# A change to a kernel

A Trainium2 kernel in raw Bass. Each change is traced through the code before it is run; then its result is given, and at the end why.

## The inputs

From the reference program:

~~~python
kernel_name = 'mk_vit_tower_cls_d2_tok_img768_r4_a4e19a'
~~~

The reference program's inputs, by name, type and shape:

~~~text
x: float32 [16, 3, 128, 128]
cls_tok: float32 [1, 1, 192]
L0_tok_ln1_g: float32 [768]
L0_tok_ln1_b: float32 [768]
L0_tok_W: float32 [768, 192]
L0_tok_b: float32 [192]
L0_tok_ln2_g: float32 [192]
L0_tok_ln2_b: float32 [192]
L0_attn_Wq: float32 [192, 192]
L0_attn_Wk: float32 [192, 192]
L0_attn_Wv: float32 [192, 192]
L0_attn_Wo: float32 [192, 192]
L0_ffn_attn_q: float32 [4, 192, 768]
L0_ffn_attn_k: float32 [4, 192, 768]
L0_ffn_attn_v: float32 [4, 192, 768]
L0_ffn_attn_o: float32 [4, 768, 192]
L0_ffn_ffn_wi: float32 [4, 192, 768]
L0_ffn_ffn_wo: float32 [4, 768, 192]
L0_ffn_ln1: float32 [4, 192]
L0_ffn_ln2: float32 [4, 192]
L0_ffn_ln_f: float32 [192]
L0_ffn_rel_emb: float32 [32, 12]
L0_ffn_gate_w: float32 [2, 192, 8]
L0_ffn_moe_w1: float32 [2, 8, 192, 768]
L0_ffn_moe_w2: float32 [2, 8, 768, 192]
L1_attn_sc_token: float32 [1, 196, 192]
L1_attn_W_qkv: float32 [192, 576]
L1_attn_W_proj: float32 [192, 192]
L1_attn_b_proj: float32 [192]
L1_ffn_w_fc_sh: float32 [192, 192]
L1_ffn_w_proj_sh: float32 [192, 192]
L1_ffn_w1: float32 [8, 192, 192]
L1_ffn_w2: float32 [8, 192, 192]
L1_ffn_router_w: float32 [8, 192]
L1_ffn_balance_bias: float32 [8]
~~~

## The kernel

This version passes the check below. Parts that the changes do not touch are left out, as marked.

~~~python
import numpy as np
import concourse.bass as bass
from concourse import mybir
from contextlib import ExitStack
F32 = mybir.dt.float32
U32 = mybir.dt.uint32
ALU = mybir.AluOpType
ACT = mybir.ActivationFunctionType
AX = mybir.AxisListType
ds = bass.ds
IMAGES, SIDE, PATCH, COLORS = 16, 8, 16, 3
D, DP = 192, 96
N = SIDE * SIDE + 1
GI = 4
G = IMAGES // GI
T = GI * N
HEADS, DH, DK = 12, 16, 64
F = 768
FC = F // 128
E = 8
SC = 196
SCH = SC // 2
HB = 6
NBUCKETS, MAX_DISTANCE = 32, 128
def bucket_one_hot():
    rel = np.arange(N - 1, -N, -1)
    nb, exact = NBUCKETS // 2, NBUCKETS // 4
    n = np.abs(rel)
    scale = np.float32(np.log(MAX_DISTANCE / exact))
    large = exact + (np.log(np.maximum(n, 1).astype(np.float32) / np.float32(exact)) / scale
                     * np.float32(nb - exact)).astype(np.int32)
    bucket = (rel > 0) * nb + np.where(n < exact, n, np.minimum(large, nb - 1))
    return (np.arange(NBUCKETS)[:, None] == bucket[None, :]).astype(np.float32)
class Count:
    LEAD = 4
    def __init__(self, sem, per):
        self.sem, self.per = sem, per
    def at(self, step, n):
        return (step + self.LEAD) * self.per + n
def vit_tower(nc, a, out):
    ctx = ExitStack()
    with ctx:
        def sb(name, shape, dt=F32):
            return ctx.enter_context(nc.sbuf_tensor(name, shape, dt))
        def ps(name, shape):
            return ctx.enter_context(nc.psum_tensor(name, shape, F32))
        counts = {}
        def count(name, engine, per=1):
            c = Count(ctx.enter_context(nc.semaphore(name)), per)
            counts.setdefault(engine, []).append(c)
            return c
        def sem(name):
            return ctx.enter_context(nc.semaphore(name))
        hT = sb("hT", [DP, 2, IMAGES * N])
        uT = sb("uT", [DP, 2, IMAGES * N])
# ... lines 56 to 73 left out
        P = sb("P", [128, GI, HEADS * N])
        PT = sb("PT", [128, 2, HEADS * N])
        hid = sb("hid", [128, 2, FC, T])
        sqg = sb("sqg", [DP, 2, T])
        sq1 = sb("sq1", [DP, 2, T])
        rn = sb("rn", [DP, T])
        biasq = sb("biasq", [N, HEADS * N])
        ident = sb("ident", [128, 128])
        ones = sb("ones", [DP, DP])
        eps5 = sb("eps5", [128, 1])
# ... lines 84 to 101 left out
        def part(p, *shape):
            n = int(np.prod(shape))
            x = moe[0:p, at[0]:at[0] + n]
            at[0] += n
            assert at[0] <= E * (2 * F + FC * D)
            names = "abcd"[:len(shape)]
            return x.rearrange(f"p ({' '.join(names)}) -> p {' '.join(names)}",
                               **dict(zip(names, shape))) if len(shape) > 1 else x
        X = part(128, COLORS * PATCH, SIDE * PATCH)
# ... lines 111 to 125 left out
        onehot = part(NBUCKETS, 2 * N - 1)
        rel = part(NBUCKETS, HEADS)
        tq = part(DP, 2, 3 * 128)
        tk = part(DP, 2, 3 * 128)
        tv = part(DP, 2, D)
        to = part(DP, 2, D)
        tmask = part(N, N)
        at[0] = 0
        lq = part(DP, 2, 3 * 128)
        lk = part(DP, 2, 3 * 128)
        lv = part(DP, 2, D)
        lp = part(DP, 2, D)
        scT = part(DP, 2, SC)
        ksc = part(128, 4, 3, SC)
        vsc = part(SCH, 2, D)
        bpr = part(DP, 2)
        PL = part(N, 2, HEADS, N + SC)
        PTo = part(128, HEADS, N)
        PTs = part(SCH, HEADS, 2, N)
        m_up = wq, wk, wv, wi
        fup = part(DP, E + 1, 2, D)
        fdn = part(DP, E + 1, 2, D)
        rtr = part(DP, 2, E)
        q3 = qT[:, 0:3, :]
        kz = hid[:, :, :, :].rearrange("p a (b j) t -> p (a b) j t", b=2)
        va = v[:, :, 0:4 * 64].rearrange("p i (a x) -> p i a x", a=4)
        yc = kT[0:N, 3:5, 0:D]
        cT = xn2
        xg = xn1
        pq = ps("pq", [128, 4, 512])
        pa = [pq[:, 0, :], pq[:, 1, :]]
        pb = [pq[:, 2, :], pq[:, 3, :]]
        py = ps("py", [128, 2, 512])
        pnc = ps("pnc", [128, 2, 512])
        pn, pc = pnc[:, 0, :], pnc[:, 1, :]
        pv_taylor = [pq[0:N, 2 * b:2 * b + 2, :].rearrange("p b x -> p (b x)") for b in range(2)]
        pv_shared = pnc[0:N, :, :].rearrange("p b x -> p (b x)")
        ctx_at = 256
        JOBS = [("q", j) for j in range(FC)] + [("k", j) for j in range(FC)]
        JOBS += [("v", i, s) for i in range(GI) for s in range(2)]
        JOBS += [("s", i, s) for i in range(GI) for s in range(2)]
        for i in range(GI):
            JOBS += [("pt", i, 0), ("pt", i, 1)]
            if i:
                JOBS += [("pv", i - 1)]
        JOBS += [("pv", GI - 1), ("o", 0), ("o", 1)]
        def place(h, starts):
            return h % starts * (HEADS // starts) + h // starts
        def by_dve(job):
            return job[0] in "so" or (job[0] == "pt" and job[2] == 1)
        NJ = len(JOBS)
        NJD = sum(by_dve(j) for j in JOBS)
        job_at = {j: k for k, j in enumerate(JOBS)}
        A2 = job_at[("pt", 0, 0)]
        assert A2 % 2 == 0 and (NJ - A2) % 4 == 2
        def bank(k):
            return pq[:, (k - A2) % 4, :] if k >= A2 else pa[k % 2]
        s_const = sem("s_const")
        s_c2 = sem("s_c2")
        s_held = sem("s_held")
        s_in = sem("s_in")
        s_tw = sem("s_tw")
        s_aw = sem("s_aw")
        s_lw = sem("s_lw")
        s_out = sem("s_out")
        l_mean = count("l_mean", "tensor")
        l_xc = count("l_xc", "vector")
        l_sq = count("l_sq", "gpsimd")
        l_var = count("l_var", "tensor")
        l_sd = count("l_sd", "scalar")
        l_inv = count("l_inv", "vector")
        l_done = count("l_done", "vector")
        t_st = sem("t_st")
        t_sd = sem("t_sd")
        t_rs = sem("t_rs")
        t_dch = sem("t_dch")
        t_xn = count("t_xn", "vector")
        t_tr = count("t_tr", "tensor", 2)
        t_ev = count("t_ev", "scalar", 6)
        t_y = count("t_y", "tensor")
        t_ych = count("t_ych", "vector", 4)
        t_ysd = count("t_ysd", "scalar")
        t_yn = count("t_yn", "vector")
        t_yt = count("t_yt", "tensor")
        t_h = count("t_h", "vector")
        t_cls = sem("t_cls")
        t_bias = sem("t_bias")
        t_bev = sem("t_bev")
        a_xg = count("a_xg", "vector")
        a_qk = count("a_qk", "tensor", 6)
        a_qkv = count("a_qkv", "scalar", 6 + GI)
        a_v = count("a_v", "tensor", GI)
# ... lines 218 to 229 left out
        w_m = sem("w_m")
        n_sq = count("n_sq", "gpsimd", 2)
        n_ms = count("n_ms", "tensor", 2)
        n_sd = count("n_sd", "scalar", 2)
# ... lines 234 to 243 left out
        p_inv = count("p_inv", "vector", GI)
        p_nrm = count("p_nrm", "gpsimd", GI)
        y_done = count("y_done", "tensor")
        y_used = count("y_used", "vector")
# ... lines 248 to 295 left out
        def credits(eng, name):
            for c in counts.get(name, []):
                eng.sem_inc(c.sem, c.LEAD * c.per)
        def wait(eng, c, step, n):
            eng.wait_ge(c.sem, c.at(step, n))
        def grp(x, g):
            return x[:, :, ds(g * T, T)]
        def over(x, n):
            return x.unsqueeze(1).broadcast_to([x.shape[0], n, x.shape[1]])
        def norms_before1(t):
            return n_ms.at(0, 0) + (t * 2 - 1 if not (isinstance(t, int) and t == 0) else 0)
        def norms_before2(t):
            return n_ms.at(0, 0) + t * 2 + 2
# ... lines 309 to 326 left out
        def _(sp):
# ... lines 328 to 352 left out
            def row(name, i):
                return a[name][ds(i, 1), :, :].rearrange("l (c p) n -> p (l c) n", c=2)
            def row128(name, i):
                return a[name][ds(i, 1), :, :].rearrange("l (j p) n -> p (l j) n", p=128)
# ... lines 357 to 391 left out
            for g in range(G):
                wait(sp, r_res, g, 1)
                for c in range(2):
                    sp.dma_start(out[c * DP:(c + 1) * DP, g * T:(g + 1) * T], hT[:, c, g * T:(g + 1) * T]).then_inc(s_out, 16)
            sp.wait_ge(s_out, 16 * 2 * G)
        TW = 16 * 14
        CONSTS = 21
        LW = 16 * (4 + 4 + 2 + 2 * E + 1)
        @block.gpsimd
        def _(pool):
            credits(pool, "gpsimd")
            for w in (tq, tk):
                pool.memset(w, 0.0).then_inc(s_const, 1)
            pool.memset(onec[:, :], 1.0).then_inc(s_const, 1)
            pool.memset(slots[:, :], 0.0).then_inc(s_const, 1)
            pool.memset(P[:, :, :], 0.0).then_inc(s_const, 1)
            pool.memset(PT[:, :, :], 0.0).then_inc(s_const, 1)
            pool.memset(ones[:, :], 1.0 / D).then_inc(s_const, 1)
            pool.memset(eps5[:, :], 1e-5).then_inc(s_const, 1)
            pool.memset(eps6[:, :], 1e-6).then_inc(s_const, 1)
            pool.memset(ident[:, :], 0.0).then_inc(s_const, 1)
            pool.memset(sel[:, :, :], 0.0).then_inc(s_const, 1)
            pool.memset(tmask, 0.5).then_inc(s_const, 1)
            pool.memset(v[:, :, :], 1.0).then_inc(s_const, 1)
            pool.iota(iot[:, :, :], [[0, GI], [1, E]], base=0, channel_multiplier=0,
                      allow_small_or_imprecise_dtypes=True).then_inc(s_const, 1)
            pool.wait_ge(s_const, 14)
            for s in range(4):
                pool.memset(slots[32 * s:32 * s + 32, s:s + 1], 1.0).then_inc(s_const, 1)
            pool.wait_ge(s_const, 18)
            pool.affine_select(out=ident[:, :], in_=ident[:, :], compare_op=ALU.not_equal, fill=1.0,
                               base=0, pattern=[[-1, 128]], channel_multiplier=1).then_inc(s_const, 1)
            pool.affine_select(out=sel[:, :, :], in_=sel[:, :, :], compare_op=ALU.not_equal, fill=1.0,
                               base=0, pattern=[[-1, E], [0, 128]], channel_multiplier=1).then_inc(s_const, 1)
            pool.affine_select(out=tmask, in_=tmask, compare_op=ALU.is_gt, fill=1.0,
                               base=0, pattern=[[-1, N]], channel_multiplier=1).then_inc(s_const, 1)
            def ln_block(k):
                with pool.Fori(0, G) as g:
                    wait(pool, l_xc, k * G + g, 1)
                    pool.tensor_tensor(sqg[:, :, :], xg[:, :, :], xg[:, :, :], ALU.mult).then_inc(l_sq.sem, 1)
            ln_block(0)
            ln_block(1)
            def n1(t):
                wait(pool, y_used, t - G, 1)
                pool.wait_ge(n_ms.sem, norms_before1(t))
                u = grp(uT, t % G)
                pool.tensor_tensor(sq1[:, :, :], u, u, ALU.mult).then_inc(n_sq.sem, 1)
            def a2(t, g):
                pass
            def a1n2(layer, t, tb, gb, kind):
                if tb is not None:
                    wait(pool, j_dve, tb, NJD)
                    pool.wait_ge(n_ms.sem, norms_before2(tb))
                    pool.tensor_tensor(sqg[:, :, :], grp(uT, gb), grp(uT, gb), ALU.mult).then_inc(n_sq.sem, 1)
                if t is not None and tb is not None:
                    n1(t + 1)
                if t is not None:
                    def norm(i):
                        wait(pool, p_inv, t, i + 1)
                        pi = P[0:N, i, :].rearrange("p (h k) -> p h k", h=HEADS)
                        pool.tensor_tensor(pi, pi, sm[:, i, :].unsqueeze(2).broadcast_to([N, HEADS, N]),
                                           ALU.mult).then_inc(p_nrm.sem, 1)
                    for i in range(GI):
                        norm(i)
            def b(kind, pair, layer, t, m, g, ta):
                pass
            wait(pool, l_done, 2 * G - 1, 1)
            t5_layers(pool, n1, a2, a1n2, b)
            with pool.Fori(0, G) as g:
                wait(pool, y_used, 4 * G - 1, 1)
                wait(pool, f_ms, g - 1, 1)
                pool.tensor_tensor(sqg[:, :, :], grp(uT, g), grp(uT, g), ALU.mult).then_inc(f_sq.sem, 1)
            wait(pool, y_done, 4 * G - 1, 1)
            for w in (lq, lk, PTo):
                pool.memset(w, 0.0).then_inc(s_c2, 1)
            ln_block(2)
            ln_block(3)
            with pool.Fori(0, G) as g:
                for e in range(E + 1):
                    hb = hid[0:DP, e % 2, 0:2, :]
                    h2 = hid[0:DP, e % 2, 2:4, :]
                    if e == 0:
                        wait(pool, r_act, g, 2)
                        wait(pool, r_dn, g - 1, E + 1)
                        pool.tensor_tensor(h2, hb, hb, ALU.mult).then_inc(r_sqr.sem, 1)
                    else:
                        wait(pool, r_mul, g, e)
                        pool.tensor_tensor(h2, hb, h2, ALU.mult).then_inc(r_sqr.sem, 1)
        @block.scalar
        def _(act):
            credits(act, "scalar")
            act.wait_ge(s_const, CONSTS)
            act.wait_ge(t_st, SIDE)
            act.activation(rs1, mv1[:, :, 1], ACT.Sqrt, bias=eps5[:, :]).then_inc(t_sd, 1)
            act.wait_ge(s_tw, TW)
            with act.Fori(0, SIDE // 2) as it:
                for par in range(2):
                    w = it * 2 + par
                    for half in range(2):
                        wait(act, t_tr, w, half + 1)
                        if half == 0:
                            wait(act, t_y, w - 2, 1)
                        for c in range(COLORS):
                            act.activation(xt[:, par, half * 3 + c, :], pa[half][:, c * 128:(c + 1) * 128],
                                           ACT.Identity, scale=gb1[:, 0, half, c:c + 1],
                                           bias=gb1[:, 1, half, c:c + 1]).then_inc(t_ev.sem, 1)
                    wait(act, t_ych, w, 3)
                    act.activation(rs2[:, par:par + 1], mv2[:, par, 1:2], ACT.Sqrt, bias=eps5[:, :]).then_inc(t_ysd.sem, 1)
            def ln_block(k):
                with act.Fori(0, G) as g:
                    wait(act, l_var, k * G + g, 1)
                    act.activation(rn[:, :], pn[0:DP, 0:T], ACT.Sqrt, bias=eps5[0:DP, :]).then_inc(l_sd.sem, 1)
            ln_block(0)
            with act.Fori(0, G) as g:
                for j in range(6):
                    wait(act, a_qk, g, j + 1)
                    if j == 0:
                        wait(act, a_s, g - 1, GI)
                    if j < 3:
                        last = act.activation(q3[:, j, :], pa[j % 2][:, 0:T], ACT.Copy)
                    else:
                        for s in range(4):
                            last = act.activation(kz[:, s, j - 3, :], pa[j % 2][:, 0:T], ACT.Copy, scale=slots[:, s:s + 1])
                    last.then_inc(a_qkv.sem, 1)
                for i in range(GI):
                    wait(act, a_v, g, i + 1)
                    act.activation(va[0:N, i, :, 0:3 * DH], pb[i % 2][0:N, 0:D].rearrange("p (a x) -> p a x", a=4),
                                   ACT.Copy).then_inc(a_qkv.sem, 1)
                for i in range(GI):
                    wait(act, a_s, g, i + 1)
                    act.activation(P[0:N, i, :].rearrange("p (b x) -> p b x", b=4), pq[0:N, :, 0:3 * N], ACT.Square,
                                   scale=0.25, bias=onec[0:N, :]).then_inc(a_sqr.sem, 1)
                for i in range(GI):
                    wait(act, a_yt, g, i + 1)
                    act.activation(cT[:, :, i * N:(i + 1) * N], pc[0:DP, 0:2 * N].rearrange("p (c n) -> p c n", c=2),
                                   ACT.Copy).then_inc(a_ct.sem, 1)
            ln_block(1)
            def n1(t):
                act.wait_ge(n_ms.sem, norms_before1(t) + 1)
                act.activation(rn[:, :], pn[0:DP, 0:T], ACT.Sqrt, bias=eps6[0:DP, :]).then_inc(n_sd.sem, 1)
            def empty(t, job, dst, src, **kw):
                wait(act, j_full, t, job_at[job] + 1)
                act.activation(dst, src, ACT.Copy).then_inc(j_act.sem, 1)
            def a2(t, g):
                for k in range(A2, NJ):
                    job = JOBS[k]
                    if by_dve(job):
                        continue
                    i = job[1]
                    if job[0] == "pt":
                        empty(t, job, PT[0:N, i % 2, 0:HB * N], bank(k)[0:N, 0:HB * N])
                    else:
                        empty(t, job, ctxT[:, :, i * N:(i + 1) * N],
                              bank(k)[:, 0:HB * N].rearrange("p (j n) -> p j n", j=FC))
            def relus(t, ks, kind, m):
                for k in ks:
                    if k == 0:
                        wait(act, y_done, t - 1, 1)
                    wait(act, u_full[kind], m, k + 1)
                    act.activation(hid[:, 0, k, :], pb[k % 2][:, 0:T], ACT.Relu).then_inc(h_act[kind].sem, 1)
            def a1n2(layer, t, tb, gb, kind):
                if t is not None:
# ... lines 554 to 556 left out
                if tb is not None:
                    act.wait_ge(n_ms.sem, norms_before2(tb) + 1)
                    act.activation(rn[:, :], pn[0:DP, 0:T], ACT.Sqrt, bias=eps6[0:DP, :]).then_inc(n_sd.sem, 1)
                if t is not None:
                    for i in range(GI):
# ... lines 562 to 564 left out
            def b(kind, pair, layer, t, m, g, ta):
# ... lines 566 to 572 left out
                if kind == 1:
                    wait(act, g_ch, m, 7)
                    act.activation(gw[:, :, 1:2], gw[:, :, 0:1], ACT.Exp).then_inc(g_exp.sem, 1)
                    for e in range(1, E + 1):
                        if e >= 2:
                            wait(act, d_done, m, e - 1)
                        for k in range(FC):
                            wait(act, u_full[1], m, e * FC + k + 1)
                            act.activation(hid[:, e % 2, k, :], pb[k % 2][:, 0:T], ACT.Gelu).then_inc(h_act[1].sem, 1)
            def exp(t, i):
                wait(act, p_sub, t, i + 1)
                act.activation(P[0:N, i, :], P[0:N, i, :], ACT.Exp).then_inc(p_exp.sem, 1)
            def a1n2_first(layer, t, tb, gb, kind):
                a1n2(layer, t, tb, gb, kind)
                if tb is None:
                    for i in range(GI):
                        exp(t, i)
            t5_layers(act, n1, a2, a1n2_first, b)
            with act.Fori(0, G) as g:
                wait(act, f_ms, g, 1)
                wait(act, f_res, g - 1, 1)
                act.activation(rn[:, :], pn[0:DP, 0:T], ACT.Sqrt, bias=eps6[0:DP, :]).then_inc(f_sd.sem, 1)
            ln_block(2)
            for j in range(3):
# ... lines 597 to 615 left out
                def exps(i, s):
                    wait(act, b_mx, g, HB * i + s + 1)
                    if s == 0:
                        wait(act, b_pt, g, HB * max(0, i - 1))
                    for h in (2 * s, 2 * s + 1):
                        last = act.activation(PL[:, i % 2, h, :], pq[0:N, h % 4, 0:N + SC], ACT.Exp, bias=mx[:, i, h:h + 1],
                                              accum_out=sm[:, i, h:h + 1])
                    last.then_inc(b_ex.sem, 1)
                def empty_ct(i):
                    wait(act, b_yt, g, i + 1)
                    act.activation(cT[:, :, i * N:(i + 1) * N], pc[0:DP, ctx_at:ctx_at + 2 * N].rearrange("p (c n) -> p c n", c=2),
                                   ACT.Copy).then_inc(b_ct.sem, 1)
# ... lines 628 to 637 left out
            with act.Fori(0, G) as g:
                wait(act, r_log, g, 1)
                act.activation(lg[:, :, :].rearrange("p i e -> p (i e)"), pn[0:N, 0:GI * E], ACT.Sigmoid).then_inc(r_sig.sem, 1)
                for e in range(E + 1):
                    wait(act, r_sqr, g, e - 1) if e >= 2 else wait(act, r_sqr, g - 1, E + 1)
                    for k in range(2):
                        wait(act, r_up, g, 2 * e + k + 1)
                        act.activation(hid[0:DP, e % 2, k, :], pb[k][0:DP, 0:T], ACT.Relu).then_inc(r_act.sem, 1)
        @block.vector
        def _(dve):
            credits(dve, "vector")
            nlink = [0]
            def link(ins, c, step, fixed=False):
                nlink[0] += 1
                ins.then_inc(c.sem, 1)
                wait(dve, c, step, nlink[0])
                if fixed:
                    dve.sem_inc(s_held, 1)
# ... lines 656 to 663 left out
            dve.wait_ge(t_sd, 1)
            dve.reciprocal(rs1, rs1).then_inc(t_rs, 1)
            dve.wait_ge(t_rs, 1)
            dve.wait_ge(s_tw, TW)
            with dve.Fori(0, SIDE // 2) as it:
                for par in range(2):
                    w = it * 2 + par
                    wait(dve, t_tr, w - 2, 2)
                    dve.tensor_scalar(xnt[:, par, :].rearrange("p (r q) -> p r q", q=PATCH),
                                      X[:, :, ds(w * PATCH, PATCH)],
                                      mv1[:, ds(w, 1), 0:1].rearrange("p a b -> p (a b)"), rs1[:, ds(w, 1)],
                                      ALU.subtract, ALU.mult).then_inc(t_xn.sem, 1)
                    nlink[0] = 0
                    wait(dve, t_y, w, 1)
# ... lines 678 to 680 left out
                    wait(dve, t_ysd, w, 1)
                    link(dve.reciprocal(rs2[:, par:par + 1], rs2[:, par:par + 1]), t_ych, w)
                    dve.tensor_scalar(ynt[:, par, :], ytk[:, par, :], mv2[:, par, 0:1], rs2[:, par:par + 1],
                                      ALU.subtract, ALU.mult).then_inc(t_yn.sem, 1)
                    wait(dve, t_yt, w, 1)
                    for c in range(2):
                        last = dve.tensor_scalar(
                            hT[:, c, :].rearrange("p (b n) -> p b n", n=N)[:, :, 1:N]
                            .rearrange("p b (h w) -> p b h w", w=SIDE)[:, :, :, ds(w, 1)]
                            .rearrange("p b h w -> p b (h w)"),
                            pn[0:DP, c * 128:(c + 1) * 128].rearrange("p (b h) -> p b h", b=IMAGES),
                            gb2[:, 0, c:c + 1], gb2[:, 1, c:c + 1], ALU.mult, ALU.add)
                    last.then_inc(t_h.sem, 1)
            for c in range(2):
                last = dve.tensor_copy(hT[:, c, 0:IMAGES * N:N], cls[:, c:c + 1].broadcast_to([DP, IMAGES]))
            last.then_inc(t_cls, 1)
            for s in range(2):
                dve.wait_ge(t_bias, s + 1)
                k0, k1 = s * 33, min(N, (s + 1) * 33)
                for b in range(2):
                    dve.tensor_copy(biasq[:, b * HB * N:(b + 1) * HB * N].rearrange("p (h k) -> p h k", h=HB)[:, :, k0:k1],
                                    pb[s][0:N, 0:(k1 - k0) * HEADS].rearrange("p (k h b) -> p b h k", b=2, h=HB)[:, b]
                                    ).then_inc(t_bev, 1)
            def ln_block(k):
                with dve.Fori(0, G) as g:
                    s = k * G + g
                    wait(dve, l_mean, s, 1)
                    wait(dve, l_done, s - 1, 1)
                    dve.tensor_tensor(xg[:, :, :], grp(hT, g), over(pn[0:DP, 0:T], 2), ALU.subtract).then_inc(l_xc.sem, 1)
                    wait(dve, l_sd, s, 1)
                    dve.reciprocal(rn[:, :], rn[:, :]).then_inc(l_inv.sem, 1)
                    wait(dve, l_inv, s, 1)
                    dve.tensor_tensor(grp(uT, g), xg[:, :, :], over(rn[:, :], 2), ALU.mult).then_inc(l_done.sem, 1)
            def own_heads(i, y, n):
                for a0 in range(0, HEADS, n):
                    last = dve.tensor_tensor(
                        yc[:, i % 2, a0 * DH:(a0 + n) * DH].rearrange("p (h d) -> p h d", h=n),
                        y[:, a0 * 64:a0 * 64 + n * (64 + DH)].rearrange("p (h x) -> p h x", x=64 + DH)[:, :, 0:DH],
                        sm[:, i, a0:a0 + n].unsqueeze(2).broadcast_to([N, n, DH]), ALU.mult)
                return last
            dve.wait_ge(t_cls, 1)
            ln_block(0)
            dve.wait_ge(s_const, CONSTS)
            with dve.Fori(0, G) as g:
                wait(dve, a_v, g - 1, GI)
                wait(dve, l_done, G - 1, 1)
                dve.tensor_copy(xg[:, :, :], grp(uT, g)).then_inc(a_xg.sem, 1)
                for i in range(GI):
                    wait(dve, a_sqr, g, i + 1)
                    p = P[0:N, i, :].rearrange("p (h n) -> p h n", h=HEADS)
                    dve.scalar_tensor_tensor(p, p, 1.0, over(tmask, HEADS), ALU.add, ALU.mult).then_inc(a_a.sem, 1)
                for i in range(GI):
                    wait(dve, a_y, g, i + 1)
                    y = pv_taylor[i % 2]
                    r = sm[:, i, :]
                    dve.reciprocal(r.unsqueeze(2), y[:, 0:HEADS * 64].rearrange("p (h x) -> p h x", x=64)[:, :, 3 * DH:3 * DH + 1]
                                   ).then_inc(a_ri.sem, 1)
                    wait(dve, a_ri, g, i + 1)
# ... lines 739 to 741 left out
                wait(dve, a_o, g, 1)
                dve.tensor_tensor(grp(hT, g), grp(hT, g), py[0:DP, :, 0:T], ALU.add).then_inc(a_res.sem, 1)
            wait(dve, a_res, G - 1, 1)
            ln_block(1)
            def norm(dst, which, g, layer, nth, signal):
                dve.wait_ge(n_sd.sem, nth)
                dve.reciprocal(rn[:, :], rn[:, :]).then_inc(n_inv.sem, 1)
                dve.wait_ge(n_inv.sem, nth)
                for c in range(2):
                    last = dve.scalar_tensor_tensor(dst[:, c, :], uT[:, c, ds(g * T, T)],
                                                    lnw[:, ds(layer, 1), which, c],
                                                    rn[:, :], ALU.mult, ALU.mult)
                last.then_inc(signal.sem, 1)
            def n1(t):
                wait(dve, j_full, t - 1, job_at[("v", GI - 1, 1)] + 1)
                norm(xn1, 0, t % G, t // G, norms_before1(t) + 1, n_x1)
            def a2(t, g):
                for i in range(GI):
                    k = job_at[("pt", i, 1)]
                    wait(dve, j_full, t, k + 1)
                    dve.tensor_copy(PT[0:N, i % 2, HB * N:], bank(k)[0:N, 0:HB * N]).then_inc(j_dve.sem, 1)
                n1(t + 1)
                for c in range(2):
                    k = job_at[("o", c)]
                    wait(dve, j_full, t, k + 1)
                    u = uT[:, c, ds(g * T, T)]
                    dve.tensor_tensor(u, u, bank(k)[0:DP, 0:T], ALU.add).then_inc(j_dve.sem, 1)
            def a1n2(layer, t, tb, gb, kind):
# ... lines 770 to 773 left out
                if t is not None:
                    def total(i):
                        wait(dve, p_exp, t, i + 1)
                        dve.reduce_sum(sm[:, i, :], P[0:N, i, :].rearrange("p (h k) -> p h k", h=HEADS), AX.X).then_inc(p_sum.sem, 1)
                        wait(dve, p_sum, t, i + 1)
                        dve.reciprocal(sm[:, i, :], sm[:, i, :]).then_inc(p_inv.sem, 1)
                    wait(dve, j_full, t - 1, NJ)
                    for i in range(GI):
# ... lines 782 to 790 left out
                        dve.tensor_tensor(pi, pi, mx[:, i, :].unsqueeze(2).broadcast_to([N, HEADS, N]),
                                          ALU.subtract).then_inc(p_sub.sem, 1)
                        if i:
                            total(i - 1)
                    total(GI - 1)
            def first_n1(t):
                if isinstance(t, int):
                    n1(t)
            def b(kind, pair, layer, t, m, g, ta):
                if kind == 1:
# ... lines 801 to 814 left out
                    wait(dve, g_cwt, m, 1)
                    dve.tensor_copy(cwT[:, :], pn[0:E, 0:T]).then_inc(g_cws.sem, 1)
                    for e in range(1, E + 1):
                        wait(dve, c_full, m, e)
                        for s in range(2):
                            wait(dve, h_act[1], m, FC * e + 3 * s + 3)
                            x = hid[:, e % 2, 3 * s:3 * s + 3, :]
                            dve.tensor_tensor(x, x, over(pc[:, 0:T], 3), ALU.mult).then_inc(h_mul.sem, 1)
                wait(dve, y_done, t, 1)
                dve.tensor_tensor(grp(uT, g), grp(uT, g), py[0:DP, :, 0:T], ALU.add).then_inc(y_used.sem, 1)
            def top2(link, src):
                for i in range(GI):
                    last = dve.max(top[:, i, :], src[:, i, :])
                link(last, fixed=True)
                for i in range(GI):
                    last = dve.max_index(idx[:, i, :], top[:, i, :], src[:, i, :])
                link(last)
                link(dve.tensor_copy(idf[:, :, :], idx[:, :, :]))
                link(dve.tensor_tensor(m1[:, :, :], iot[:, :, :], idf[:, :, 0:1].broadcast_to([N, GI, E]), ALU.is_equal))
                link(dve.tensor_tensor(m2[:, :, :], iot[:, :, :], idf[:, :, 1:2].broadcast_to([N, GI, E]), ALU.is_equal))
            dve.wait_ge(t_bev, 4)
            wait(dve, l_done, 2 * G - 1, 1)
            t5_layers(dve, first_n1, a2, a1n2, b)
            with dve.Fori(0, G) as g:
# ... lines 839 to 842 left out
                for c in range(2):
                    ins = dve.scalar_tensor_tensor(xg[:, c, :], uT[:, c, ds(g * T, T)], lnf[:, c:c + 1],
                                                   rn[:, :], ALU.mult, ALU.mult)
                    link(ins, f_ch, g)
                dve.tensor_tensor(grp(hT, g), grp(hT, g), xg[:, :, :], ALU.add).then_inc(f_res.sem, 1)
            wait(dve, f_res, G - 1, 1)
            ln_block(2)
            with dve.Fori(0, G) as g:
                wait(dve, b_v, g - 1, GI)
                wait(dve, l_done, 3 * G - 1, 1)
                dve.tensor_copy(xg[:, :, :], grp(uT, g)).then_inc(b_xg.sem, 1)
                def maxima(i, s):
                    wait(dve, b_s, g, HB * i + s + 1)
                    b = 2 * (s % 2)
                    dve.tensor_reduce(mx[:, i, 2 * s:2 * s + 2], pq[0:N, b:b + 2, 0:N + SC], AX.X, ALU.max,
                                      negate=True).then_inc(b_mx.sem, 1)
                for s in range(HB):
                    maxima(0, s)
                for i in range(GI):
# ... lines 862 to 873 left out
                    wait(dve, b_ex, g, HB * (i + 1))
                    dve.reciprocal(sm[:, i, :], sm[:, i, :]).then_inc(b_ri.sem, 1)
                    wait(dve, b_ri, g, i + 1)
                    wait(dve, b_y, g, i + 1)
# ... lines 878 to 885 left out
            with dve.Fori(0, G) as g:
                nlink[0] = 0
                wait(dve, r_dn, g - 1, E + 1)
                wait(dve, l_done, 4 * G - 1, 1)
                dve.tensor_copy(xg[:, :, :], grp(uT, g)).then_inc(r_xg.sem, 1)
                wait(dve, r_sig, g, 1)
                ch = lambda x, **kw: link(x, r_ch, g, **kw)
# ... lines 893 to 897 left out
                ch(dve.tensor_scalar(gw[:, :, 0:1], gw[:, :, 0:1], 1e-20, None, ALU.add))
                ch(dve.reciprocal(gw[:, :, 1:2], gw[:, :, 0:1]))
                assert nlink[0] == r_ch.per, nlink
                dve.tensor_tensor(cw[:, :, :], m1[:, :, :], gw[:, :, 1:2].broadcast_to([N, GI, E]), ALU.mult).then_inc(r_cw.sem, 1)
                wait(dve, r_cwt, g, 1)
                dve.tensor_copy(cwT[:, :], pn[0:E, 0:T]).then_inc(r_cws.sem, 1)
                for e in range(1, E + 1):
                    hb = hid[0:DP, e % 2, 0:2, :]
                    h2 = hid[0:DP, e % 2, 2:4, :]
                    wait(dve, r_c, g, e)
                    wait(dve, r_act, g, 2 * e + 2)
                    if e >= 2:
                        wait(dve, r_dn, g, e - 1)
                    dve.tensor_tensor(h2, hb, over(pc[0:DP, 0:T], 2), ALU.mult).then_inc(r_mul.sem, 1)
                wait(dve, r_dn, g, E + 1)
                dve.tensor_tensor(grp(hT, g), grp(hT, g), py[0:DP, :, 0:T], ALU.add).then_inc(r_res.sem, 1)
        @block.tensor
        def _(pe):
            credits(pe, "tensor")
            def mm2(dst, lhs, rhs):
                for c in range(2):
                    last = pe.matmul(dst, lhs(c), rhs(c), start=c == 0, stop=c == 1)
                return last
            pe.wait_ge(s_const, CONSTS)
            pe.wait_ge(s_tw, TW)
            with pe.Fori(0, SIDE // 2) as it:
                for par in range(2):
                    w = it * 2 + par
                    wait(pe, t_xn, w, 1)
                    for half in range(2):
                        wait(pe, t_ev, w - 1, 3 * half + 3)
                        for c in range(COLORS):
                            k = c * 256 + half * 128
                            last = pe.transpose(pa[half][:, c * 128:(c + 1) * 128], xnt[:, par, k:k + 128], ident[:, :])
                        last.then_inc(t_tr.sem, 1)
                    wait(pe, t_ev, w, 6)
                    wait(pe, t_ych, w - 1, 1)
                    for j in range(6):
                        last = pe.matmul(pb[0][:, 0:D], xt[:, par, j, :], wtok[:, j // 3, j % 3, :], start=j == 0, stop=j == 5)
                    last.then_inc(t_y.sem, 1)
                    wait(pe, t_yn, w, 1)
                    wait(pe, t_h, w - 1, 1)
                    for c in range(2):
                        last = pe.transpose(pn[0:DP, c * 128:(c + 1) * 128], ynt[:, par, c * DP:(c + 1) * DP], ident[:, :])
                    last.then_inc(t_yt.sem, 1)
            wait(pe, t_ych, SIDE - 1, 1)
            for k in range(N):
                s, kk = k // 33, k % 33
                last = pe.matmul(pb[s][0:N, kk * HEADS:(kk + 1) * HEADS], onehot[:, N - 1 - k:2 * N - 1 - k], rel,
                                 start=True, stop=True)
                if k in (32, N - 1):
                    last.then_inc(t_bias, 1)
            def ln_block(k):
                with pe.Fori(0, G) as g:
                    s = k * G + g
                    wait(pe, l_sd, s - 1, 1)
                    mm2(pn[0:DP, 0:T], lambda c: ones[:, :], lambda c: hT[:, c, ds(g * T, T)]).then_inc(l_mean.sem, 1)
                    wait(pe, l_sq, s, 1)
                    mm2(pn[0:DP, 0:T], lambda c: ones[:, :], lambda c: sqg[:, c, :]).then_inc(l_var.sem, 1)
            pe.wait_ge(t_cls, 1)
            ln_block(0)
            pe.wait_ge(s_aw, 16 * 6)
            pe.wait_ge(t_bev, 4)
            with pe.Fori(0, G) as g:
                wait(pe, a_xg, g, 1)
                for j in range(6):
                    if j < 2:
                        wait(pe, a_sqr, g - 1, GI)
                    else:
                        wait(pe, a_qkv, g, j - 1)
                    w = tq if j < 3 else tk
                    mm2(pa[j % 2][:, 0:T], lambda c: w[:, c, (j % 3) * 128:(j % 3 + 1) * 128],
                        lambda c: xg[:, c, :]).then_inc(a_qk.sem, 1)
                for i in range(GI):
                    if i < 2:
                        wait(pe, a_yn, g - 1, GI)
                    else:
                        wait(pe, a_qkv, g, 6 + i - 1)
                    mm2(pb[i % 2][0:N, 0:D], lambda c: xg[:, c, i * N:(i + 1) * N], lambda c: tv[:, c, :]).then_inc(a_v.sem, 1)
                wait(pe, a_qkv, g, 6 + GI)
                for i in range(GI):
                    wait(pe, a_sqr, g, i)
                    for h in range(HEADS):
                        last = pe.matmul(pq[0:N, h % 4, h // 4 * N:(h // 4 + 1) * N],
                                         kz[:, h % 4, h // 4, i * N:(i + 1) * N],
                                         q3[:, h // 4, i * N:(i + 1) * N], start=True, stop=True)
# ... lines 984 to 1001 left out
                for o in range(2):
                    last = mm2(py[0:DP, o, 0:T], lambda c: to[:, c, o * DP:(o + 1) * DP], lambda c: cT[:, c, :])
                last.then_inc(a_o.sem, 1)
            wait(pe, a_res, G - 1, 1)
            ln_block(1)
            def n1(t):
                pe.wait_ge(n_sq.sem, norms_before1(t) + 1)
                pe.wait_ge(n_sd.sem, norms_before1(t))
                mm2(pn[0:DP, 0:T], lambda c: ones[:, :], lambda c: sq1[:, c, :]).then_inc(n_ms.sem, 1)
            def bank_free(t, k):
                if A2 + 2 <= k < A2 + 4:
                    return
                step, kk = (t - 1, NJ + k - 2) if k < 2 else (t, k - 4 if k >= A2 + 4 else k - 2)
                mine = by_dve(JOBS[kk])
                n = sum(by_dve(j) == mine for j in JOBS[:kk + 1])
                wait(pe, j_dve if mine else j_act, step, n)
# ... lines 1018 to 1042 left out
            def a1n2(layer, t, tb, gb, kind):
                if t is not None:
                    pe.wait_ge(w_a, (layer + 1) * 4 * 16)
                    wait(pe, n_x1, t, 1)
                    for k in range(2 * FC):
                        bank_free(t, k)
                        w, j = (wq if k < FC else wk), k % FC
                        mm2(pa[k % 2][:, 0:T], lambda c: w[:, c, j * 128:(j + 1) * 128], lambda c: xn1[:, c, :]).then_inc(j_full.sem, 1)
                if tb is not None:
                    pe.wait_ge(n_sq.sem, norms_before2(tb) + 1)
                    pe.wait_ge(n_sd.sem, norms_before2(tb))
                    mm2(pn[0:DP, 0:T], lambda c: ones[:, :], lambda c: sqg[:, c, :]).then_inc(n_ms.sem, 1)
                if t is not None:
                    for i in range(GI):
                        for s in range(2):
                            k = job_at[("v", i, s)]
                            bank_free(t, k)
                            mm2(pa[k % 2][0:N, 0:F // 2], lambda c: xn1[:, c, i * N:(i + 1) * N],
                                lambda c: wv[:, c, s * F // 2:(s + 1) * F // 2]).then_inc(j_full.sem, 1)
                    if tb is None:
                        for i in range(GI):
                            scores(t, i)
            def scores(t, i):
                wait(pe, j_act, t, 2 * FC)
                for s in range(2):
                    k = job_at[("s", i, s)]
                    bank_free(t, k)
                    for hh in range(HB):
                        h = 2 * hh + s
                        r = DK * s
                        last = pe.matmul(pa[k % 2][0:N, hh * N:(hh + 1) * N],
                                         qT[r:r + DK, h // 2, i * N:(i + 1) * N],
                                         kT[r:r + DK, h // 2, i * N:(i + 1) * N], start=True, stop=True)
                    last.then_inc(j_full.sem, 1)
            def b(kind, pair, layer, t, m, g, ta):
                def up(e):
                    for k in range(FC):
# ... lines 1080 to 1087 left out
                        if e or k >= 2:
                            wait(pe, h_act[kind], m, e * FC + k - 1)
                        mm2(pb[k % 2][:, 0:T], lambda c: w[:, c, k * 128:(k + 1) * 128],
                            lambda c: xn2[:, c, :]).then_inc(u_full[kind].sem, 1)
                def down(e, experts):
                    w = wf[:, :, :] if e == 0 else w2[:, e - 1]
                    for o in range(2):
                        for k in range(FC):
                            last = pe.matmul(py[0:DP, o, 0:T], w[:, k, o * DP:(o + 1) * DP], hid[:, e % 2, k, :],
                                             start=e == 0 and k == 0, stop=e == experts and k == FC - 1)
                    return last
# ... lines 1099 to 1103 left out
                if kind == 1:
                    pe.wait_ge(w_m, (pair + 1) * (2 * E + 1) * 16)
                    for i in range(GI):
                        last = mm2(pn[0:N, i * E:(i + 1) * E], lambda c: xn2[:, c, i * N:(i + 1) * N], lambda c: gate[:, c, :])
                    last.then_inc(g_log.sem, 1)
                    up(1)
# ... lines 1110 to 1114 left out
                    return
                last.then_inc(d_done.sem, 1)
                wait(pe, g_cw, m, 1)
                for i in range(GI):
                    last = pe.transpose(pn[0:E, i * N:(i + 1) * N], cw[:, i, :], ident[0:N, 0:N])
                last.then_inc(g_cwt.sem, 1)
                wait(pe, g_cws, m, 1)
                for e in range(1, E + 1):
                    pe.matmul(pc[:, 0:T], sel[:, e - 1, :], cwT[:, :], start=True, stop=True).then_inc(c_full.sem, 1)
                    if e < E:
                        up(e + 1)
                    wait(pe, h_mul, m, 2 * e)
                    last = down(e, E)
                    last.then_inc((d_done if e < E else y_done).sem, 1)
            wait(pe, l_sd, 2 * G - 1, 1)
            t5_layers(pe, n1, a2, a1n2, b)
            with pe.Fori(0, G) as g:
                wait(pe, f_sq, g, 1)
                wait(pe, f_sd, g - 1, 1)
                mm2(pn[0:DP, 0:T], lambda c: ones[:, :], lambda c: sqg[:, c, :]).then_inc(f_ms.sem, 1)
            wait(pe, f_res, G - 1, 1)
            wait(pe, f_sd, G - 1, 1)
            ln_block(2)
            pe.wait_ge(s_lw, LW)
            for j in range(3):
                if j == 2:
                    pe.wait_ge(b_scv, 1)
                mm2(pa[j % 2][:, 0:SC], lambda c: lk[:, c, j * 128:(j + 1) * 128], lambda c: scT[:, c, :]).then_inc(b_sc, 1)
            for j in range(2):
                mm2(pb[j][0:SCH, 0:D], lambda c: scT[:, c, j * SCH:(j + 1) * SCH], lambda c: lv[:, c, :]).then_inc(b_sc, 1)
            pe.wait_ge(b_scv, 5)
            with pe.Fori(0, G) as g:
                wait(pe, b_xg, g, 1)
                for j in range(6):
                    if j < 2:
                        wait(pe, b_ex, g - 1, HB * GI)
                    else:
                        wait(pe, b_qkv, g, j - 1)
                    w = lq if j < 3 else lk
                    mm2(pa[j % 2][:, 0:T], lambda c: w[:, c, (j % 3) * 128:(j % 3 + 1) * 128],
                        lambda c: xg[:, c, :]).then_inc(b_qk.sem, 1)
                for i in range(GI):
                    if i >= 2:
                        wait(pe, b_qkv, g, 6 + i - 1)
                    mm2(pb[i % 2][0:N, 0:D], lambda c: xg[:, c, i * N:(i + 1) * N], lambda c: lv[:, c, :]).then_inc(b_v.sem, 1)
                wait(pe, b_qkv, g, 6 + GI)
                def two_scores(i, s):
                    if HB * i + s >= 2:
                        wait(pe, b_ex, g, HB * i + s - 1)
                    for h in (2 * s, 2 * s + 1):
                        q = q3[:, h // 4, i * N:(i + 1) * N]
                        pe.matmul(pq[0:N, h % 4, 0:N], q, kz[:, h % 4, h // 4, i * N:(i + 1) * N], start=True, stop=True)
                        last = pe.matmul(pq[0:N, h % 4, N:N + SC], q, ksc[:, h % 4, h // 4, :], start=True, stop=True)
                    last.then_inc(b_s.sem, 1)
                def transpose_ctx(i):
                    wait(pe, b_yn, g, i + 1)
                    wait(pe, b_ct, g, i)
                    for c in range(2):
                        last = pe.transpose(pc[0:DP, ctx_at + c * N:ctx_at + (c + 1) * N], yc[:, i % 2, c * DP:(c + 1) * DP], ident[0:N, 0:N])
                    last.then_inc(b_yt.sem, 1)
# ... lines 1175 to 1212 left out
            ln_block(3)
            wait(pe, l_sd, 4 * G - 1, 1)
            with pe.Fori(0, G) as g:
                wait(pe, r_xg, g, 1)
# ... lines 1217 to 1220 left out
                def up(e):
                    for k in range(2):
                        if e:
                            wait(pe, r_act, g, 2 * e + k - 1)
                        mm2(pb[k][0:DP, 0:T], lambda c: fup[:, e, c, k * DP:(k + 1) * DP],
                            lambda c: xg[:, c, :]).then_inc(r_up.sem, 1)
                def down(e):
                    for o in range(2):
                        for c in range(2):
                            last = pe.matmul(py[0:DP, o, 0:T], fdn[:, e, c, o * DP:(o + 1) * DP], hid[0:DP, e % 2, 2 + c, :],
                                             start=e == 0 and c == 0, stop=e == E and c == 1)
                    last.then_inc(r_dn.sem, 1)
# ... lines 1233 to 1250 left out
_AS_THEY_ARE = [
# ... lines 1252 to 1256 left out
def kernel(**inputs):
# ... lines 1258 to 1276 left out
    a = {n[3:]: nc.dram_tensor(n, x.shape, _mybir.dt.from_np(x.dtype), kind="ExternalInput").ap()
         for n, x in arrays.items()}
    out = nc.dram_tensor("out_T", (D, IMAGES * N), F32, kind="ExternalOutput").ap()
# ... lines 1280 to 1283 left out
~~~

## The check

Each version is built for the chip and then run in the instruction-level simulator with its race detector on. The run must end, and the outputs must be finite and agree with the reference within bounds. A version can fail by a data race, a semaphore race, a deadlock, NaN or inf, wrong values, a read of memory that it has not written, or a refusal by the build. The simulator fills memory that was never written with NaN and refuses most reads of bytes that still belong to an earlier tile.

## Change 1, to the kernel above

~~~diff
--- before.py
+++ after.py
@@ -147,6 +147,8 @@
         fdn = part(DP, E + 1, 2, D)
         rtr = part(DP, 2, E)
         q3 = qT[:, 0:3, :]
+        lsq = hid[0:DP, :, :, :].rearrange("p a j t -> p (a j) t")[:, 0:2 * G, :].rearrange("p (g c) t -> p g c t", c=2)
+        lrn = hid[0:DP, 1, 2:2 + G, :]
         kz = hid[:, :, :, :].rearrange("p a (b j) t -> p (a b) j t", b=2)
         va = v[:, :, 0:4 * 64].rearrange("p i (a x) -> p i a x", a=4)
         yc = kT[0:N, 3:5, 0:D]
@@ -190,7 +192,8 @@
         s_out = sem("s_out")
         l_mean = count("l_mean", "tensor")
         l_xc = count("l_xc", "vector")
-        l_sq = count("l_sq", "gpsimd")
+        l_sq0 = count("l_sq0", "gpsimd")
+        l_sq1 = count("l_sq1", "scalar")
         l_var = count("l_var", "tensor")
         l_sd = count("l_sd", "scalar")
         l_inv = count("l_inv", "vector")
@@ -426,9 +429,9 @@
             pool.affine_select(out=tmask, in_=tmask, compare_op=ALU.is_gt, fill=1.0,
                                base=0, pattern=[[-1, N]], channel_multiplier=1).then_inc(s_const, 1)
             def ln_block(k):
-                with pool.Fori(0, G) as g:
+                for g in range(G):
                     wait(pool, l_xc, k * G + g, 1)
-                    pool.tensor_tensor(sqg[:, :, :], xg[:, :, :], xg[:, :, :], ALU.mult).then_inc(l_sq.sem, 1)
+                    pool.tensor_tensor(lsq[:, g, 0, :], grp(uT, g)[:, 0, :], grp(uT, g)[:, 0, :], ALU.mult).then_inc(l_sq0.sem, 1)
             ln_block(0)
             ln_block(1)
             def n1(t):
@@ -498,9 +501,12 @@
                     wait(act, t_ych, w, 3)
                     act.activation(rs2[:, par:par + 1], mv2[:, par, 1:2], ACT.Sqrt, bias=eps5[:, :]).then_inc(t_ysd.sem, 1)
             def ln_block(k):
-                with act.Fori(0, G) as g:
+                for g in range(G):
+                    wait(act, l_xc, k * G + g, 1)
+                    act.activation(lsq[:, g, 1, :], grp(uT, g)[:, 1, :], ACT.Square).then_inc(l_sq1.sem, 1)
+                for g in range(G):
                     wait(act, l_var, k * G + g, 1)
-                    act.activation(rn[:, :], pn[0:DP, 0:T], ACT.Sqrt, bias=eps5[0:DP, :]).then_inc(l_sd.sem, 1)
+                    act.activation(lrn[:, g, :], pq[0:DP, g, 0:T], ACT.Sqrt, bias=eps5[0:DP, :]).then_inc(l_sd.sem, 1)
             ln_block(0)
             with act.Fori(0, G) as g:
                 for j in range(6):
@@ -702,15 +708,15 @@
                                     pb[s][0:N, 0:(k1 - k0) * HEADS].rearrange("p (k h b) -> p b h k", b=2, h=HB)[:, b]
                                     ).then_inc(t_bev, 1)
             def ln_block(k):
-                with dve.Fori(0, G) as g:
+                for g in range(G):
+                    wait(dve, l_mean, k * G + g, 1)
+                    dve.tensor_tensor(grp(uT, g), grp(hT, g), over(pq[0:DP, g, 0:T], 2), ALU.subtract).then_inc(l_xc.sem, 1)
+                for g in range(G):
                     s = k * G + g
-                    wait(dve, l_mean, s, 1)
-                    wait(dve, l_done, s - 1, 1)
-                    dve.tensor_tensor(xg[:, :, :], grp(hT, g), over(pn[0:DP, 0:T], 2), ALU.subtract).then_inc(l_xc.sem, 1)
                     wait(dve, l_sd, s, 1)
-                    dve.reciprocal(rn[:, :], rn[:, :]).then_inc(l_inv.sem, 1)
+                    dve.reciprocal(lrn[:, g, :], lrn[:, g, :]).then_inc(l_inv.sem, 1)
                     wait(dve, l_inv, s, 1)
-                    dve.tensor_tensor(grp(uT, g), xg[:, :, :], over(rn[:, :], 2), ALU.mult).then_inc(l_done.sem, 1)
+                    dve.tensor_tensor(grp(uT, g), grp(uT, g), over(lrn[:, g, :], 2), ALU.mult).then_inc(l_done.sem, 1)
             def own_heads(i, y, n):
                 for a0 in range(0, HEADS, n):
                     last = dve.tensor_tensor(
@@ -948,13 +954,14 @@
                 if k in (32, N - 1):
                     last.then_inc(t_bias, 1)
             def ln_block(k):
-                with pe.Fori(0, G) as g:
-                    s = k * G + g
-                    wait(pe, l_sd, s - 1, 1)
-                    mm2(pn[0:DP, 0:T], lambda c: ones[:, :], lambda c: hT[:, c, ds(g * T, T)]).then_inc(l_mean.sem, 1)
-                    wait(pe, l_sq, s, 1)
-                    mm2(pn[0:DP, 0:T], lambda c: ones[:, :], lambda c: sqg[:, c, :]).then_inc(l_var.sem, 1)
+                for g in range(G):
+                    mm2(pq[0:DP, g, 0:T], lambda c: ones[:, :], lambda c: grp(hT, g)[:, c, :]).then_inc(l_mean.sem, 1)
+                for g in range(G):
+                    wait(pe, l_sq0, k * G + g, 1)
+                    wait(pe, l_sq1, k * G + g, 1)
+                    mm2(pq[0:DP, g, 0:T], lambda c: ones[:, :], lambda c: lsq[:, g, c, :]).then_inc(l_var.sem, 1)
             pe.wait_ge(t_cls, 1)
+            pe.wait_ge(t_bev, 4)
             ln_block(0)
             pe.wait_ge(s_aw, 16 * 6)
             pe.wait_ge(t_bev, 4)
@@ -1136,6 +1143,7 @@
             wait(pe, f_sd, G - 1, 1)
             ln_block(2)
             pe.wait_ge(s_lw, LW)
+            wait(pe, l_sd, 3 * G - 1, 1)
             for j in range(3):
                 if j == 2:
                     pe.wait_ge(b_scv, 1)
~~~

### Trace

**Step 1, the diff by hunk.**
1. Adds `lsq`, `lrn`: views of `hid`.
2. `l_sq` (gpsimd) becomes `l_sq0` (gpsimd) and `l_sq1` (scalar).
3. Pool `ln_block`: Python loop, squares `uT` half 0 into `lsq[:, g, 0]`.
4. Act `ln_block`: squares `uT` half 1 into `lsq[:, g, 1]`, then four Sqrts from `pq[0:DP, g]` into `lrn[:, g]`.
5. DVE `ln_block`: four subtractions into `uT`, then reciprocals in `lrn` and the in-place product; the `l_done s - 1` wait goes.
6. PE `ln_block`: four means, then four variances, in `pq` banks 0 to 3; the `l_sd s - 1` wait goes; `t_bev` 4 is awaited before block 0.
7. PE waits `l_sd` at step `3 * G - 1` before the `pa` writes after block 2.

**Step 2, shapes of the views.** `hid` is [128, 2, 6, 260]. Merging (a j) gives 12 rows of 260. `lsq` takes rows 0 to 7 as [96, 4, 2, 260]; `lrn` is a=1, j=2..5, which is rows 8 to 11, shape [96, 4, 260]. They are disjoint, and no space is added. `grp(uT, g)[:, 0, :]` is [96, 260], equal to `lsq[:, g, 0, :]`. `over(lrn[:, g, :], 2)` gives [96, 2, 260]. A Python int in `ds(g * T, T)` also occurs in `first_n1`, which runs `n1` only for an int t.

**Step 3, operand legality.** Pool touches only `uT` and `hid`, both SBUF. Act reads SBUF or PSUM and writes SBUF. Square without a bias takes the same form as `ACT.Relu` and `ACT.Gelu` here. The DVE subtraction has one PSUM input. The product's two SBUF inputs start at partition 0. Each PE output is 260 fp32 = 1040 B inside a 2 KiB bank. Nothing is refused by these rules.

**Step 4, semaphore numbers.** `at(s, 1)` is s + 5, and each count gets 4 credits from its engine. Block 0, g=0: `l_mean` reaches 5, awaited 5; g=3: 8 against 8. Block 1, g=2: s=6, awaited 11, which is 4 credits and 7 increments. Block 3, g=3: s=15, awaited 20, with 4 + 16 increments. `l_sq0` increments only on Pool and `l_sq1` only on Act, each credited by that engine's `credits`. The added `wait(pe, l_sd, 3 * G - 1, 1)` wants 16 = 4 + 12. All exact; each semaphore has one incrementing engine.

**Step 5, can the two-loop form deadlock?** PE issues four means with no inner wait. DVE takes them and raises `l_xc` four times. Pool and Act need only `l_xc`; PE's variances need both squares; Act's Sqrts need `l_var` and come after all its squares; DVE's second loop needs `l_sd`. Act's square 3 does not depend on any variance. `t_bev` before block 0 is raised by DVE before its own `ln_block(0)` and depends on `t_bias`, already issued by PE. No cycle forms.

**Step 6, races inside one block.** Is bank g overwritten while DVE reads the mean? The variance waits for `l_sq0` g, raised after `l_xc` g, attached to that subtraction: ordered. Other groups use other banks, so PE at g+1 and DVE at g do not collide under the Trainium skill's PSUM bank × quadrant rule. Does DVE overwrite `uT` while Pool or Act still reads it? Product g waits `l_sd` g, after `l_var` g, after both squares. `lrn` goes Act, `l_sd`, reciprocal, `l_inv`, product. The removed `l_done` wait protected one shared `xg` and `rn`, now replaced by per-group storage. The removed `l_sd` wait protected one shared `pn` bank, likewise replaced. Each variance's c=0 matmul has start set, so the mean is overwritten rather than added to.

**Step 7, entering block 0.** `pa` held the tokenizer transposes; PE had `wait(pe, t_ev, w, 6)` for w=7, so Act's reads are over. `pb` held the bias products; DVE's four copies raise `t_bev`, and the new wait for 4 stands before the first mean. Without it banks 2 and 3 would be open. `hT` is complete by `t_cls`. `hid` has no printed earlier use.

**Step 8, leaving block 0.** PE's first `pa` write waits `a_xg`, which follows DVE's wait for `l_done` G-1. So all Sqrts have read `pq` and all products have read `lrn`. The `kz` writes in `hid` come after `a_qk`, later still. `pb` for `a_v` is behind the same wait.

**Step 9, block 1.** PE waits `a_res` G-1, which follows `a_o`, hence `a_ct`, the context chain and every Taylor score. Reads of `pq` by `a_sqr` and `pv_taylor` are finished, and PE's reads of `kz` too. Pool and Act write `hid` only after `l_xc`, downstream of that. Leaving: PE waits `n_x1` before `pa`; it comes from a norm whose Pool square waits `l_done` 2G-1. Covered. The first `relus` write to `hid` is later.

**Step 10, block 2.** PE waits `f_res` and `f_sd` G-1. These follow `f_sq`, which follows `y_used` 4G-1, hence the last `y_done`: expert activations have left `pb` and PE's `down` has left `hid`. Pool's last read of `uT` is followed by `f_sq`, `f_ms`, `f_sd`, then DVE's subtraction. Leaving: the scT projections write `pa[0]`, `pa[1]`, `pb` without waiting for `b_xg`. Previously that was harmless, since the norm lived in `pn`; now Act reads banks 0 to 3. The added wait for 16 covers all twelve Sqrts before j=0.

**Step 11, block 3.** PE's entry lines (1175 to 1212) and DVE's (878 to 885) are left out. The mean already read `hT`, so it needs the last `b_res` in the version that passes; the printed `b_ex`, `b_y`, `b_yt` chain puts the reads of `pq` before that result. The `kz` reads precede `b_ex`. Leaving: PE has `l_sd` 4G-1 and `r_xg`, and `r_xg` comes after DVE's `l_done` 4G-1. The `hid` writes by `r_act` follow `r_up`. Closed except for the unseen entry wait.

**Step 12, values.** Mean uses 1/D, the centred value goes to `uT`, its square is averaged into the variance, the root with eps5 is inverted, and the product lands in `uT`. That is the same arithmetic. `xg`, `rn` and `sqg` are no longer written here; the later copies and norms write them before reading.

**Step 13, weighing.** No fault was found. The riskiest new access is the use of all four `pq` banks by the norms, above all after block 2, and `wait(pe, l_sd, 3 * G - 1, 1)` closes it; `pe.wait_ge(t_bev, 4)` closes the entry to block 0. The remaining doubt is the hidden entry to block 3 and hidden uses of `hid`. The version is expected to pass.

Verdict before the run: it passes the check (chance of passing: 90 in 100).

### Result

The version passed the check.

## Why change 1 passed

A near version failed with a data race:

~~~text
PsumBankConflict: PSUM bank conflict (core 0): PE WRITE(pq) and the earlier Activation READ(pq) both use PSUM bank 0, partitions 0-31, and nothing orders them: the earlier instruction is Activation instruction #1223 and engine PE is only synchronized with Activation instructions through #1222.
Prior Instruction I-2092 : ACT Activation wait:S[l_var]>=13 out=[dt.float32@hid_set+2080:[[3120, 96], [1, 260]]] in=[dt.float32@pq_set:[[2048, 96], [1, 260]], dt.float32@eps5_set:[[1, 96], [1, 1]], 1, 0] func=ActivationFunctionType.Sqrt  update:S[l_sd]++1
[cut]
~~~

From that version to this one:

~~~diff
--- before.py
+++ after.py
@@ -1144,4 +1144,5 @@
             ln_block(2)
             pe.wait_ge(s_lw, LW)
+            wait(pe, l_sd, 3 * G - 1, 1)
             for j in range(3):
                 if j == 2:
~~~

The likeliest break was the exit from `ln_block(2)`. The norms now use `pq[0:DP, g, 0:T]`, banks 0 to 3. PE issues its four pairs of variance matmuls and, in the near version, waits only for `s_lw` before the first two `scT` projections, which write `pa[0]` and `pa[1]`: banks 0 and 1 of the same four. In the original kernel the Sqrt read `pn`, part of `pnc`, so these writes could not meet it.

The added `wait(pe, l_sd, 3 * G - 1, 1)` asks for 11 + 4 + 1 = 16, which is 4 credits plus the twelve Sqrts of three blocks. PE therefore starts the projections only when Act has read every bank.

The near version lacks only that line. Its message names the Sqrt waiting for `l_var` >= 13 (step 8, block 2, g = 0), reading `pq` bank 0 and writing `hid` at 2080 = 8 x 260, the first row of `lrn`. PE was synchronised with Act only through #1222, likely the last Square, covered by `l_sq1`; the Sqrt is #1223. The PE write is likely the j = 0 projection.

The deciding rule is in the message and in the Trainium skill's PSUM page: two engines on one bank × quadrant need an ordering. The entry to block 0 is kept by `pe.wait_ge(t_bev, 4)`; removing it was not run.

On a chip. No chip run of this version is shown, and a pass in the simulator leaves that open.

The trace in hindsight. The forecast was right. Step 10 decided it: without the added wait the projections can write a bank that a Sqrt still reads, and the wait for 16 covers all twelve; the near version's message shows the conflict for bank 0. Step 9 leaves out the more direct exit guard of block 1, `wait(pe, l_sd, 2 * G - 1, 1)`, but its own chain holds. Step 11 rested on left-out lines for the entry to block 3; the pass settles that doubt, and that of hidden uses of `hid`, for the simulator's checks.

To carry over. When a stage's intermediates move into PSUM banks that other stages use, check at each call's entry and exit that the next writer waits for the last reader on the other engine; a wait on that engine's earlier instruction, such as the Square before the Sqrt, does not cover it.
